# A change to a kernel

A Trainium2 kernel in raw Bass. Each change is traced through the code before it is run; then its result is given, and at the end why.

## The inputs

From the reference program:

~~~python
kernel_name = 'mk_gnn_resnorm_d2_gnn_r32_08b7fe'
_drawn_inputs = setup_inputs
def setup_inputs(seed: int=0):
    np.random.seed(seed)
    _w = jnp.asarray
    def _rec_inputs():
        import jax
        import jax.numpy as jnp
        _gk = jax.random.key(seed)
        x = -0.0002117 + 1 * jax.random.normal(jax.random.fold_in(_gk, 1), (3125, 256), jnp.float32)
        src = jax.random.randint(jax.random.fold_in(_gk, 2), (50000,), 0, 3125, jnp.int32)
        dst = jnp.minimum((3125 * jax.random.uniform(jax.random.fold_in(_gk, 3), (50000,)) ** 2.0).astype(jnp.int32), 99999)
        _o = jnp.argsort(dst, stable=True)
        src = src[_o]
        dst = dst[_o]
        edge_weight = jax.random.uniform(jax.random.fold_in(_gk, 12), (50000,), jnp.float32, 0.0, 1)
        return (x, src, dst, edge_weight)
    x, src, dst, edge_weight = _rec_inputs()
    def _L0_gnn_setup():
        import jax, jax.numpy as jnp
        import numpy as np
        N_NODES = 3125
        N_EDGES = 50000
        IN_FEATS = 256
        OUT_FEATS = 256
        key = jax.random.key(seed)
        k_h, k_norm, k_w, k_b, k_src, k_dst = jax.random.split(key, 6)
        stdv = 1.0 / np.sqrt(OUT_FEATS)
        return {'h': jax.random.normal(k_h, (N_NODES, IN_FEATS), dtype=jnp.float32), 'sym_norm': jax.random.uniform(k_norm, (N_EDGES,), dtype=jnp.float32), 'W': jax.random.uniform(k_w, (IN_FEATS, OUT_FEATS), dtype=jnp.float32, minval=-stdv, maxval=stdv), 'b': jax.random.uniform(k_b, (OUT_FEATS,), dtype=jnp.float32, minval=-stdv, maxval=stdv), 'src': jax.random.randint(k_src, (N_EDGES,), 0, N_NODES, dtype=jnp.int32), 'dst': jax.random.randint(k_dst, (N_EDGES,), 0, N_NODES, dtype=jnp.int32)}
    _L0_gnn_all = _L0_gnn_setup()
    _L0_gnn_in = {k: v for k, v in _L0_gnn_all.items() if k in ('W', 'b')}
    del _L0_gnn_all
    def _L1_gnn_setup():
        import jax, jax.numpy as jnp
        import numpy as np
        N_NODES = 50000
        N_EDGES = 25000
        HIDDEN = 256
        K_HOP = 3
        key = jax.random.key(seed)
        k1, k2, k3, k4 = jax.random.split(key, 4)
        x = jax.random.normal(k1, (N_NODES, HIDDEN), dtype=jnp.float32)
        W = jax.random.normal(k2, (K_HOP, HIDDEN, HIDDEN), dtype=jnp.float32) / jnp.sqrt(HIDDEN).astype(jnp.float32)
        b = jnp.zeros((K_HOP, HIDDEN), dtype=jnp.float32)
        src = jax.random.randint(k3, (N_EDGES,), 0, N_NODES, dtype=jnp.int32)
        dst = jax.random.randint(k4, (N_EDGES,), 0, N_NODES, dtype=jnp.int32)
        return {'x': x, 'W': W, 'b': b, 'src': src, 'dst': dst}
    _L1_gnn_all = _L1_gnn_setup()
    _L1_gnn_in = {k: v for k, v in _L1_gnn_all.items() if k in ('W', 'b')}
    del _L1_gnn_all
    return {'x': x, 'src': src, 'dst': dst, 'edge_weight': edge_weight, 'L0_gnn_W': _L0_gnn_in['W'], 'L0_gnn_b': _L0_gnn_in['b'], 'L1_gnn_W': _L1_gnn_in['W'], 'L1_gnn_b': _L1_gnn_in['b']}
def setup_inputs(seed=0):
    import zlib
    import numpy as np
    out = dict(_drawn_inputs(seed))
    spreads = {'L1_gnn_b': (0.0, 0.1)}
    factors = {'L0_gnn_b': 2.893}
    for name, (base, spread) in spreads.items():
        noise = np.random.default_rng([zlib.crc32(name.encode()), seed]).standard_normal(out[name].shape)
        drawn = base * np.exp(spread * noise) if base else spread * noise
        out[name] = jnp.asarray(drawn.astype(out[name].dtype))
    for name, factor in factors.items():
        out[name] = (out[name] * factor).astype(out[name].dtype)
    return out
~~~

## The kernel

This version passes the check below. Parts that the changes do not touch are left out, as marked.

~~~python
import concourse.bass as bass
from concourse import mybir
from contextlib import ExitStack
F32 = mybir.dt.float32
F16 = mybir.dt.float16
BF16 = mybir.dt.bfloat16
I32 = mybir.dt.int32
ALU = mybir.AluOpType
ACT = mybir.ActivationFunctionType
AX = mybir.AxisListType
P = 128
N, D, E = 3125, 256, 50000
HOPS = 3
NT = -(-N // P)
NLAST = N - (NT - 1) * P
NPAD = NT * P
HALVES = D // P
PARTS = 3
BC = 2
UB = 4
UC = UB * BC
NU = -(-E // (P * UC))
CH = NU * UC
SETS = 2
NPAIRS = NU // 2
assert NU == 2 * NPAIRS + 1
NB = NU * UB
W = 64
WB = 32
WA = 16
ND = 1536
GC = 512
GD = ND // GC
AW = ND + WA
ACCW = NPAD + W
MN = NT * WA
LEAD = 9
DENSE_UNITS = 11
HOP_UNITS = 15
ROW_BLOCKS = 6
FIRST = NU - HOP_UNITS
EVACS = (4, 8, DENSE_UNITS)
CHOOSE = 3
REST = 24
TAILS = {8: (0, 2), 9: (2, 5), 10: (5, 8), 11: (8, 12), 12: (12, 17), 13: (17, 21), 14: (21, REST)}
EARLY_TILES = 8
LATE_UNITS = 12
LOOP_UNITS = NU - LATE_UNITS
LOOP_PAIRS = LOOP_UNITS // 2
assert LOOP_UNITS == 2 * LOOP_PAIRS + 1
LATE_TAILS = {1: (0, 2), 2: (2, 4), 3: (4, 6), 4: (6, 8), 5: (8, 10), 6: (10, 12), 7: (12, 15), 8: (15, 18),
              9: (18, 20), 10: (20, 21), 11: (21, 22)}
LATE_REST = 24
LAG = 3
CHUNKS = -(-E // P)
assert CHUNKS > CH - BC
COUNTED = 3
REST_1 = 22
DEGREES = {6: (0, 8), 10: (8, 16), 11: (16, 19), 12: (19, 21), 13: (21, 22)}
SCALED = [*DEGREES.values(), (REST_1, NT)]
PADU = 2
HEAD = 21
PAD_DST = 8000
EXACT = 256.0
BEHIND = 1
HALF = UB // 2
LINE = 32
def settled(i, b):
    tiles = max([hi for u, (lo, hi) in [*TAILS.items(), *DEGREES.items()] if u <= i], default=0)
    return tiles - 1 if i == HOP_UNITS - 1 and b < HALF else tiles
def needed(u, b):
    late = [hi for i, (lo, hi) in LATE_TAILS.items() if LOOP_UNITS + i <= u + 1]
    return max([settled(u - FIRST, b), *late, (LATE_REST if b >= HALF else LATE_REST - 1) if u == NU - 1 else 0])
def late_tails(i, b):
    lo, hi = LATE_TAILS.get(i, (0, 0))
    return [lo + k for k in range(hi - lo) if k * (2 if hi - lo == 2 else 1) == b]
def tails_in(f, i):
    lo, hi = TAILS.get(i, (0, 0))
    return lo, min(hi, REST_1) if f == 1 else hi
def tails_at(f, i, blocks):
    lo, hi = tails_in(f, i)
    return [lo + k for k in range(hi - lo) if min(k + int(i == DENSE_UNITS), UB - 1) in blocks]
def slots_of(b, u=0):
    return [k for k in range(b * BC, (b + 1) * BC) if u * UC + k < CHUNKS]
NEED_STEPS = [n for n in range(NB) if n == 0 or needed(*divmod(n, UB)) > needed(*divmod(n - 1, UB))]
SPREAD = 16
EPS = 1e-5
def gnn_program(nc, x, src_c, dst_c, wt_c, dst_r, w0, b0, w1, b1, out):
    ctx = ExitStack()
    with ctx:
        def sb(name, shape, dt):
            return ctx.enter_context(nc.sbuf_tensor(name, shape, dt))
        def ps(name, shape):
            return ctx.enter_context(nc.psum_tensor(name, shape, F32))
        def sem(name):
            return ctx.enter_context(nc.semaphore(name))
        stat_d = nc.dram_tensor("stat_d", (2, CH), F32).ap()
        x1_d = nc.dram_tensor("x1_d", (NPAD, D), F32).ap()
        hp_d = [nc.dram_tensor(f"hp_d{i}", (NPAD, PARTS * D), BF16).ap() for i in range(2)]
# ... lines 100 to 108 left out
        KEY, SRCR, LOC, WT, SRCT = range(5)
# ... lines 110 to 132 left out
        A = sb("A", [P, NT, AW], BF16)
# ... lines 134 to 140 left out
        IN_ROWS = ROW_BLOCKS * BC * PARTS * D // 2 // D
# ... lines 142 to 146 left out
        def in_hp(shape, dt):
            at[0] = -(-at[0] // LINE) * LINE
            size = 1
            for n in shape[1:]:
                size *= n
            size *= 2 if dt in (F32, I32) else 1
            view = hp_flat[0:shape[0], at[0]:at[0] + size]
            at[0] += size
            return view if dt is BF16 else view.bitcast(dt)
        RD = BC * BC * P
# ... lines 157 to 180 left out
        def row_slot(p, k):
            n = p * UC + k
            return rows_f[:, n * D:n * D + D]
        def row_of(n, k):
            return n % ROW_BLOCKS * BC + k % BC
# ... lines 186 to 195 left out
        def xp_of(f):
            return xp_mid if 0 < f < HOPS else xp
        def vv_of(f):
            return vv_mid if 0 < f < HOPS else vv
# ... lines 200 to 203 left out
        psA = [ps(f"psA{i}", [P, 2 * GC]) for i in range(2)]
        psG = ps("psG", [P, GC])
        psH = ps("psH", [P, GC])
        psW = [ps(f"psW{i}", [P, GC]) for i in range(2)]
        hist = psH[:, 0:NT]
        def share_bank(f, i):
            return psG if i == 0 else psH
        def share(f, b):
            at = (b % 2) * HALVES * W
            bank = share_bank(f, b // 2) if f or b < 2 else psW[b - 2]
            return bank[:, at:at + HALVES * W].rearrange("p (h d) -> p h d", h=HALVES)
        def share_deg(f, b):
            at = 2 * HALVES * W + (b % 2) * W
            return share_bank(f, b // 2)[0:1, at:at + W]
# ... lines 218 to 229 left out
        s_dve = sem("s_dve")
# ... lines 231 to 241 left out
        s_csum = sem("s_csum")
# ... lines 243 to 245 left out
        s_path = sem("s_path")
        s_turn = sem("s_turn")
        HOP_LANDED = [sem(f"hop_landed{g}") for g in range(ROW_BLOCKS)]
        def landed_by(f, n):
            own = [16 * len(slots_of(m % UB, FIRST + m // UB)) for m in range(n % ROW_BLOCKS, HOP_UNITS * UB, ROW_BLOCKS)]
            return (f - 1) * sum(own) + sum(own[:n // ROW_BLOCKS + 1])
        def phase_sems(f):
            first, last, name = f == 0, f == HOPS, f"f{f}"
            def only(use, what):
                return sem(f"{name}_{what}") if use else None
# ... lines 256 to 280 left out
        S = [phase_sems(f) for f in range(HOPS + 1)]
        EARLY = {
# ... lines 283 to 287 left out
            "degs": sem("early_degs"),
        }
        LATE = {
# ... lines 291 to 295 left out
        def tile_rows(t):
            return NLAST if t == NT - 1 else P
        def even_parts(t):
            even = tile_rows(t) // SPREAD * SPREAD
            return [r for r in ((0, even), (even, tile_rows(t))) if r[0] < r[1]]
        def rounds_of(eng):
            return eng.value_load(scal[0:1, 0:1], min_val=1, max_val=NPAD // WA + 1)
        def build_pairs_of(eng):
            return eng.value_load(scal[0:1, 1:2], min_val=1, max_val=NPAIRS)
        def loop_pairs_of(eng):
            return eng.value_load(scal[0:1, 2:3], min_val=LOOP_PAIRS, max_val=NPAIRS)
        def loop_units_of(eng):
            return eng.value_load(scal[0:1, 3:4], min_val=LOOP_UNITS - 1, max_val=NU * (NPAD // WA + 1))
        def extra_rounds_of(eng):
            return eng.value_load(scal[0:1, 4:5], min_val=0, max_val=NPAD // WA + 1)
        def first_block_loops(eng, unit, ahead=None, after_first=None, after_build=None, after_loops=None):
# ... lines 312 to 314 left out
            nbu = 2 * nbp + 1
            def pair(m, j, build):
                for p in (1, 0):
                    u = 2 * m + 2 - p
                    use = j * NPAIRS + m if p else j * (NPAIRS + 1) + m + 1
                    unit(u, p, use, j * NU + u, j * nbu + u if build else None, j * (2 * NPAIRS) + u)
            with eng.Fori(0, rounds) as j:
# ... lines 322 to 326 left out
                with eng.Fori(0, nbp) as m:
                    pair(m, j, True)
                if after_build:
                    after_build(j * nbu + nbu, nbu)
                eng.wait_ge(s_scal, 2)
                npl = loop_pairs_of(eng)
                with eng.If(nbp < npl):
                    with eng.Fori(nbp, npl) as m:
                        pair(m, j, False)
                if after_loops:
                    after_loops(j, npl)
        def loop_end(eng):
            return eng.snap(loop_units_of(eng) * UB)
        def free_at(first, q, b):
            return q * UB + UB + b + 1 if first else q * UB + b + 1
        def build_banks(b):
            return [psA[b % 2][:, c * GC:c * GC + MN] for c in range(BC)]
        def col_sum(g):
            return (psA[1][0:1, 0:GC], psA[1][0:1, GC:2 * GC], psH[0:1, 0:GC])[g]
        def lin_bank(f, t):
            if f == 0 and t >= LATE_REST:
                return psW[t % 2][:, 0:D]
            return psA[int(f > 0 and t >= EARLY_TILES)][:, (t % 2) * GC:(t % 2) * GC + D]
        def turned(lo, hi):
            return psA[0][:, GC + lo:GC + hi]
        def psD(g, h):
            return psA[g][:, h * GC:(h + 1) * GC] if g < 2 else psW[h][:, :]
        OPEN0, CLOSE0 = 12, 4
        PER0 = OPEN0 + CLOSE0
        CLEARS = 3
        ADDA = 1 + (UB - 1) * BC
        block = ctx.enter_context(nc.Block())
        @block.sync
        def _(sp):
            sp.dma_start(drow_i[:, :], dst_r).then_inc(s_inr, 16)
            sp.dma_start(src[:, 0:CH], src_c).then_inc(s_src, 16)
            sp.dma_start(dst_i[:, :], dst_c).then_inc(s_in, 16)
            sp.dma_start(wt[:, :], wt_c).then_inc(s_in, 16)
            sp.wait_ge(s_srow, 1)
            sp.dma_start(stat_d.rearrange("k (p j) -> p k j", j=BC * BC), srow[:, :, :]).then_inc(s_sd, 16)
            sp.wait_ge(s_sd, 16)
            sp.dma_start(stat[:, :, :], stat_d.unsqueeze(0).to_broadcast([P, 2, CH])).then_inc(s_st, 16)
            sp.dma_start(W0[:, :, :], w0.rearrange("(h p) n -> p h n", p=P)).then_inc(s_wts, 16)
            sp.dma_start(b0s[:, :], b0.unsqueeze(0).to_broadcast([P, D])).then_inc(s_wts, 16)
            sp.dma_start(b1s[:, :, :], b1.unsqueeze(0).to_broadcast([P, HOPS, D])).then_inc(s_wts, 16)
            for f in range(HOPS + 1):
# ... lines 373 to 377 left out
                def load(t):
                    k, n = t % depth, P if last else tile_rows(t)
                    if t >= depth:
                        sp.wait_ge(s["free"], t - depth + 1)
                    if t == NT - 1 and f == 0:
                        sp.wait_ge(s_const, 2)
                    sp.dma_start(slots[0:n, k, :], source[t * P:t * P + n, :]).then_inc(s["xin"][k], 16)
# ... lines 385 to 387 left out
                for step in range(NT + 3):
                    t = step
                    if (f == 0 or last) and t < NT:
# ... lines 391 to 395 left out
                        else:
                            sp.wait_ge(s["nrm"], t + 1)
                            for lo, hi in even_parts(t):
                                sp.dma_start(out[t * P + lo:t * P + hi, :],
                                             xp[lo:hi, t % 4, :]).then_inc(s["out"][t % 4], 16)
                    t = step - 3
                    if not last and t >= 0:
                        sp.wait_ge(s["low"], t + 1)
                        sp.dma_start(hp_d[f % 2][t * P:(t + 1) * P, :],
# ... lines 405 to 415 left out
        def _(pool):
# ... lines 417 to 426 left out
            def gather_unit(p, q, j):
                for b in range(UB):
                    pool.wait_ge(S[0]["staged"], (q + SETS * j) * UB + b + 1)
                    pool.sem_inc(s_tick, 1)
                    for c in range(BC):
                        k = b * BC + c
                        at = p * UC + k
                        pool.indirect_dma_start(row_slot(p, k), None, x,
                                                bass.IndirectOffsetOnAxis(ap=stage[:, at:at + 1], axis=0)
                                                ).then_inc(S[0]["landed"][p][b], 16)
            for p in range(SETS):
                gather_unit(p, p, 0)
            for lo, hi in zip(NEED_STEPS, [*NEED_STEPS[1:], NB]):
                pool.memset(need[:, lo:hi], float(needed(*divmod(lo, UB)) * P)).then_inc(s_need, 1)
            pool.wait_ge(s_scal, 1)
            with pool.Fori(0, rounds_of(pool)) as j:
# ... lines 443 to 451 left out
            for i in range(LATE_UNITS):
                u = LOOP_UNITS + i
                p = u % 2
                for b, k in [(b, k) for b in range(UB) for k in slots_of(b, u)]:
# ... lines 456 to 461 left out
                    pool.indirect_dma_start(row_slot(p, k), None, x,
                                            bass.IndirectOffsetOnAxis(ap=src[:, u * UC + k:u * UC + k + 1], axis=0)
                                            ).then_inc(LATE["landed"][p][b], 16)
            pool.wait_ge(s_path, 1)
            extra = extra_rounds_of(pool)
            for f in range(1, HOPS + 1):
# ... lines 468 to 473 left out
                def hop_gather(r, n, k, column):
                    pool.indirect_dma_start(rows[:, row_of(n, k), :], None, hp_d[(f - 1) % 2],
                                            bass.IndirectOffsetOnAxis(ap=column, axis=0)
                                            ).then_inc(r["landed"][n % ROW_BLOCKS], 16)
# ... lines 478 to 499 left out
        def _(act):
# ... lines 501 to 503 left out
            nc.scalar.copy(acc[:, :, :].rearrange("p h n -> p (h n)"),
                           zcol[:, 0:1].to_broadcast([P, HALVES * ACCW])).then_inc(S[0]["added"], 1)
            def evacuate(b, n):
                act.wait_ge(s_adda, n * BC + 1)
                for c, bank in enumerate(build_banks(b)):
                    act.wait_ge(s_bld, n * BC + c + 1 + UC)
                    nc.scalar.copy(share_a[:, b * BC + c, :], bank).then_inc(s_evac, 1)
            def stage_block(u, p, b):
                at = p * UC + b * BC
                nc.scalar.copy(stage[:, at:at + BC],
                               src[:, bass.ds(u * UC + b * BC, BC)]).then_inc(S[0]["staged"], 1)
            def first_unit(u, p, use, q, qb, late):
                for b in range(UB):
                    if qb is not None:
                        evacuate(b, qb * UB + b)
                    if b == 0:
                        columns_of_next(u, p, q)
                    if b >= BEHIND:
                        stage_next(u, p, q, b - BEHIND)
                    elif not isinstance(u, int):
                        stage_next(u - 1, (p - 1) % SETS, q - 1, b + UB - BEHIND)
            def columns_of_next(u, p, q):
                if not isinstance(u, int):
                    act.wait_ge(S[0]["hot"], q * UB)
                nc.scalar.copy(unit_tabs[(p + 1) % SETS][:, :, :].rearrange("p i c -> p (i c)"),
                               edge_mem[:, bass.ds(u * 5 * UC + 5 * UC, 5 * UC)]).then_inc(s_unit, 1)
            def stage_next(u, p, q, b):
                act.wait_ge(S[0]["done"], q * UB + (SETS * UB + b + 1))
                stage_block(u + SETS, p, b)
            def stage_rest(j, loop_groups):
                last = loop_groups * SETS
                for b in range(UB - BEHIND, UB):
                    stage_next(last, 0, j * NU + last, b)
            def clear():
                for bank in (psG, *psW):
                    nc.scalar.copy(bank[:, :], zcol[:, 0:1].to_broadcast([P, GC])).then_inc(s_clear, 1)
            def open_round(j):
                with act.If(j > 0):
# ... lines 542 to 562 left out
            def tail(f, steps):
# ... lines 564 to 566 left out
                for t in steps:
# ... lines 568 to 572 left out
                    if not last and 0 <= a < NT:
# ... lines 574 to 579 left out
                        nc.scalar.activation(hp[:, a, 0, :], xp[:, a % 4, :], ACT.Relu if f else ACT.Copy,
                                             scale=scale).then_inc(s["vhi"], 1)
                    m = t - 2
                    if not last and 0 <= m < NT:
# ... lines 584 to 589 left out
            tail(0, range(NT + 2))
            act.wait_ge(s_path, 1)
            extra = extra_rounds_of(act)
            for f in range(1, HOPS + 1):
                s = S[f]
                def stage_early(i, b):
                    nc.scalar.copy(stage[:, b * BC:(b + 1) * BC],
                                   src[:, bass.ds(i * UC + b * BC, BC)]).then_inc(EARLY["staged"], 1)
# ... lines 598 to 609 left out
                for t in range(NT + 2):
                    for g, (lo, hi) in enumerate(SCALED):
                        if f == 1 and lo == t:
                            act.wait_ge(s_deg, g + 2)
                            nc.scalar.activation(norm[:, 1, lo:hi], norm[:, 1, lo:hi], ACT.Sqrt).then_inc(s_norm, 1)
                    tail(f, [t])
        @block.vector
        def _(dve):
            chain = [0]
            def start(ins):
                chain[0] += 1
                ins.then_inc(s_dve, 1)
                return chain[0]
            def link(ins):
                dve.wait_ge(s_dve, start(ins))
# ... lines 625 to 628 left out
            def v(name, *args, **kw):
                link(ops[name](*args, **kw))
            def by_unit(tab):
                return tab[:, :].rearrange("p (u c) -> p u c", c=UC)
            def column(i):
                return edge_tab[:, :, i, :]
            def per_chunk(tab):
                return tab[:, :].unsqueeze(2).to_broadcast([P, NB, BC])
            def per_block(tab):
                return tab[:, :].rearrange("p (b c) -> p b c", c=BC)
# ... lines 639 to 699 left out
            def open_block(j):
                with dve.If(j > 0):
                    first_close(j * NU)
                    run_chain(S[0]["round"], j * PER0, close_first)
                run_chain(S[0]["round"], j * PER0 + CLOSE0, open_first)
                dve.wait_ge(s_clear, j * CLEARS + CLEARS)
                dve.sem_inc(s_tick, 1)
            def plan_late(j):
                dve.wait_ge(s_need, len(NEED_STEPS))
                with dve.If(j < 1):
                    for step in plan:
                        link(step())
                    dve.sem_inc(s_scal, 1)
            def run_chain(chained, done, steps):
                for i, make in enumerate(steps):
                    make().then_inc(chained, 1)
                    dve.wait_ge(chained, done + i + 1)
                dve.sem_inc(s_tick, 1)
# ... lines 718 to 763 left out
            def starts(tab, at, n, most):
                _, regs = nc.values_load_multi_w_load_instructions(
                    tab[0:1, bass.ds(at, n)], engines=[mybir.EngineType.DVE], min_val=0, max_val=most,
                    skip_runtime_bounds_check_because="the starts are clamped to it")
                return regs
            def add_gather(b, gst, q, width):
                dve.wait_ge(S[0]["done"], q * UB + (SETS - 1) * UB + (1 if b < 2 else b) + 1)
                dve.wait_ge(S[0]["added"], q * UB + b + 1)
                win = acc[:, :, bass.ds(gst[b], width)]
                vec.tensor_tensor(win, win, share(0, b)[:, :, 0:width], ALU.add).then_inc(S[0]["added"], 1)
            def add_build(b, c, ast, n):
                dve.wait_ge(s_evac, n * BC + c + 1 + 2 * BC)
                dve.wait_ge(s_adda, n * BC + c + ADDA)
                win = A[:, :, bass.ds(ast[b * BC + c], WA)]
                vec.tensor_tensor(win, win, share_a[:, b * BC + c, :].rearrange("p (q d) -> p q d", d=WA),
                                  ALU.add).then_inc(s_adda, 1)
            def count_late(u, p):
                def spread(tab, n):
                    at = tab[:, bass.ds(u * COUNTED - COUNTED, COUNTED)]
                    return at.unsqueeze(2).to_broadcast([P, COUNTED, n])
                vec.tensor_tensor(hot_l[p][:, :, :], iotr[:, :].unsqueeze(1).to_broadcast([P, COUNTED, P]),
                                  spread(late_r, P), ALU.is_equal)
                vec.tensor_tensor(hot_lq[p][:, :, 0:NT], iotr[:, 0:NT].unsqueeze(1).to_broadcast([P, COUNTED, NT]),
                                  spread(late_q, NT), ALU.is_equal).then_inc(s_late, 1)
# ... lines 788 to 795 left out
                def gather_add(b):
                    if adds:
                        add_gather(b, gst, q, width)
                def build_add(b, c):
                    if builds:
                        add_build(b, c, ast, (qb - 1) * UB + b)
# ... lines 802 to 807 left out
                    def spread(i, n):
                        return unit_tab[:, i, c0:c0 + BC].unsqueeze(2).to_broadcast([P, BC, n])
# ... lines 810 to 844 left out
            def close_build(qb, nbu):
                ast = starts(atab, nbu * UC, UC, ND)
                for b in range(UB):
                    for c in range(BC):
                        add_build(b, c, ast, (qb - 1) * UB + b)
            def first_close(q):
                gst = starts(gtab, NU * UB, UB, NPAD)
                for b in range(UB):
                    add_gather(b, gst, q, W)
# ... lines 854 to 857 left out
            def source_norms():
                dve.wait_ge(s_hist, 1)
                v("ts", norm[:, 0, :], hist, 1.0, None, ALU.max)
                vec.reciprocal(norm[:, 0, :], norm[:, 0, :]).then_inc(s_deg, 1)
                v("red", viol[:, :], hist, axis=AX.X, op=ALU.max)
                vec.tensor_scalar(viol[:, :], viol[:, :], EXACT, None, ALU.is_gt).then_inc(s_viol, 1)
            def first_sparse():
                v("ts", bt0[:, :], uidx[:, :], float(1 - NU), None, ALU.add)
                v("red", bt1[:, :], per_block(stat[:, 1, :]), axis=AX.X, op=ALU.max)
                v("stt", bt1[:, :], bt1[:, :], float(ND), bt0[:, :], ALU.is_ge, ALU.mult)
                v("red", scf[:, 2:3], bt1[:, :], axis=AX.X, op=ALU.min)
                v("ts", scf[:, 2:3], scf[:, 2:3], float(NU - 1), float(FIRST), ALU.add, ALU.is_ge)
            def choose_path():
                dve.wait_ge(s_vsum, 1)
                v("ts", thr[:, 1:2], psH[:, P:P + 1], 0.0, None, ALU.is_equal)
                v("ts", thr[:, 0:1], thr[:, 1:2], float(ND), None, ALU.mult)
                v("tt", scf[:, 2:3], scf[:, 2:3], thr[:, 1:2], ALU.mult)
                v("stt", scf[:, 2:3], scf[:, 0:1], 1.0, scf[:, 2:3], ALU.is_equal, ALU.mult)
                v("tt", scf[:, 2:3], scf[:, 2:3], scf[:, 3:4], ALU.mult)
                v("ts", scf[:, 2:3], scf[:, 2:3], -1.0, 1.0, ALU.mult, ALU.add)
                v("tt", scf[:, 2:3], scf[:, 2:3], scf[:, 0:1], ALU.mult)
                vec.tensor_copy(scal[:, 4:5], scf[:, 2:3]).then_inc(s_path, 1)
            def tail(f, steps):
                s = S[f]
# ... lines 882 to 944 left out
            reset_gather = [
                lambda: vec.tensor_reduce(gbase[:, :], per_block(stat[:, 0, :]), axis=AX.X, op=ALU.min)]
            next_gather = [
                lambda: vec.tensor_scalar(gbase[:, :], gbase[:, :], float(W), float(NPAD), ALU.add, ALU.min)]
            park = [lambda: vec.memset(gbase[:, :], float(NPAD))]
            PERH = len(select) + len(next_gather)
            def late_add(i, b, gst):
                n = (1 if b < 2 else b) + 1
                if i == 0:
                    dve.wait_ge(S[0]["done"], end + (2 * UB + n))
                    dve.wait_ge(S[0]["added"], end + (UB + b + 1))
                else:
                    dve.wait_ge(LATE["done"], i * UB - UB + n)
                    dve.wait_ge(LATE["added"], i * UB - UB + b)
                win = acc[:, :, bass.ds(gst[b], W)]
                vec.tensor_tensor(win, win, share(0, b), ALU.add).then_inc(LATE["added"] if i else S[0]["added"], 1)
            for i in range(LATE_UNITS):
# ... lines 962 to 966 left out
                    gst = starts(late_gtab, i * UB - UB, UB, NPAD)
                for b in range(UB):
                    if i < SETS:
                        dve.wait_ge(S[0]["done"], end + (i * UB + UB + b + 1))
                    else:
                        dve.wait_ge(LATE["done"], (i - SETS) * UB + b + 1)
                    for k in slots_of(b, u):
                        last = vec.tensor_scalar(hot_w[p][:, k, :], iotw[:, :], edge_tab[:, u, LOC, k:k + 1],
                                                 edge_tab[:, u, WT, k:k + 1], ALU.is_equal, ALU.mult)
                    last.then_inc(LATE["hot"], 1)
                    for n in {0: (0, 1), 1: (2,), 2: (3,)}.get(b, ()):
                        late_add(i, n, gst)
                    behind = i * UB + b - LAG
                    if behind >= 0:
                        tail(0, late_tails(*divmod(behind, UB)))
                if i == 0:
                    source_norms()
                    first_sparse()
                if i == 3:
                    choose_path()
                if i == 5:
                    for step in (*reset_gather, *select):
                        link(step())
            gst = starts(late_gtab, LATE_UNITS * UB - UB, UB, NPAD)
            for b in range(UB):
                late_add(LATE_UNITS, b, gst)
                if b == HALF:
                    tail(0, range(LATE_REST - 2, LATE_REST))
            tail(0, range(LATE_REST, NT + 3))
            dve.wait_ge(s_norm, 1)
            dve.wait_ge(s_path, 1)
            extra = extra_rounds_of(dve)
            def hots(r, u, pair):
                at = u * UC + pair * BC
                n = 2 * BC
                vec.tensor_tensor(hot_1[:, pair * BC:pair * BC + n, :],
                                  iotr[:, 0:W].unsqueeze(1).to_broadcast([P, n, W]),
                                  dsel_all[:, bass.ds(at, n)].unsqueeze(2).to_broadcast([P, n, W]),
                                  ALU.is_equal).then_inc(r["hot"], 1)
            def hots_first(r, u):
                for pair in (0, 2):
                    hots(r, u, pair)
            hots_first(S[1], FIRST)
            for k in range(4):
                dve.wait_ge(S[0]["out"][k], 16 * len(range(k, NT, 4)))
            dve.wait_ge(S[0]["low"], NT)
            v("set", indeg[:, ND:], 0.0)
            dve.wait_ge(s_csum, 1)
            for g in range(GD):
                last = vec.tensor_scalar(indeg[:, g * GC:(g + 1) * GC], col_sum(g), thr[0:1, 1:2], None, ALU.mult)
            last.then_inc(s_ind, 1)
            dve.wait_ge(s_ind, 1)
            for f in range(1, HOPS + 1):
                s = S[f]
                def hop_unit(r, u, q, between=None):
                    gst = starts(gtab, u * UB + UB, UB, NPAD)
                    for pair in (0, 2):
                        dve.wait_ge(r["done"], q * UB + UB + pair + 2)
                        for b in (pair, pair + 1):
                            dve.wait_ge(r["added"], q * UB + UB + b)
                            win = acc[:, :, bass.ds(gst[b], W)]
                            vec.tensor_tensor(win, win, share(f, b), ALU.add).then_inc(r["added"], 1)
                            if f == 1:
                                dve.wait_ge(r["degs"], q * UB + UB + b)
                                win = indeg[:, bass.ds(gst[b], W)]
                                vec.tensor_tensor(win, win, share_deg(f, b), ALU.add).then_inc(r["degs"], 1)
                        if not isinstance(u, int) or u + 1 < NU:
                            hots(r, u + 1, pair)
                        if between:
                            between(pair)
                def scale(g):
                    lo, hi = SCALED[g]
                    dve.wait_ge(s_turn, g + 1)
                    v("ts", norm[:, 1, lo:hi], turned(lo, hi), 1.0, None, ALU.max)
                    vec.reciprocal(norm[:, 1, lo:hi], norm[:, 1, lo:hi]).then_inc(s_deg, 1)
                def tail_steps(steps):
                    for t in steps:
                        for g, (lo, hi) in enumerate(SCALED):
                            if f == 1 and lo == t:
                                dve.wait_ge(s_norm, g + 2)
                        tail(f, [t])
                def open_adds(r):
                    dve.sem_inc(r["added"], UB)
                    if f == 1:
                        dve.sem_inc(r["degs"], UB)
                def dense_out(g, to):
                    dve.wait_ge(s["added"], to * UB + UB)
                    dve.wait_ge(s["dense"], g + 1)
                    for h in range(HALVES):
                        win = acc[:, h, g * GC:(g + 1) * GC]
                        vec.scalar_tensor_tensor(win, psD(g, h), thr[:, 1:2], win, ALU.mult,
                                                 ALU.add).then_inc(s["aggr"], 1)
                    dve.wait_ge(s["aggr"], (g + 1) * HALVES)
                dve.wait_ge(s["clear"], NT if f == 1 else 2)
                with dve.If(extra > 0):
                    if f == 1:
                        open_adds(EARLY)
                    run_chain(s["round"], 0, reset_gather)
                    with dve.Fori(0, extra) as j:
                        run_chain(s["round"], j * PERH + 1, select)
                        hots_first(EARLY, 0)
                        with dve.Fori(0, NU) as i:
                            hop_unit(EARLY, i, extra * ((f - 1) * NU) + j * NU + i)
                        run_chain(s["round"], j * PERH + 1 + len(select), next_gather)
                    run_chain(s["round"], extra * PERH + 1, park + select)
                    dve.wait_ge(EARLY["added"], extra * (f * NU * UB) + UB)
                    if f == 1:
                        dve.wait_ge(EARLY["degs"], extra * (NU * UB) + UB)
                        hots_first(EARLY, FIRST)
                    dve.sem_inc(s_tick, 1)
                open_adds(s)
                if f > 1:
                    hots_first(s, FIRST)
                for i in range(HOP_UNITS):
                    def between(pair):
                        tail_steps(tails_at(f, i, (UB - 1,) if pair else range(UB - 1)))
                        if f == 1 and pair and i in DEGREES:
                            scale(SCALED.index(DEGREES[i]))
                    hop_unit(s, FIRST + i, i, between)
                    if i + 1 in EVACS:
                        dense_out(EVACS.index(i + 1), i + 1)
                if f == 1:
                    scale(len(SCALED) - 1)
                tail_steps(range(REST_1 if f == 1 else REST, NT + 3))
        @block.tensor
        def _(pe):
            mm = nc.tensor.matmul
            pe.wait_ge(s_const, 2)
            mm(psH[:, 0:P], zeros[:, :], zeros[:, :], start=True, stop=False)
            pe.sem_inc(s_bld, UC)
            pe.sem_inc(S[0]["done"], SETS * UB)
            def first_round(j):
                pe.wait_ge(s_clear, j * CLEARS + CLEARS)
                pe.wait_ge(S[0]["added"], j * NU * UB + (UB + 1))
            def first_unit(u, p, use, q, qb, late):
                s = S[0]
                first = isinstance(u, int)
                for b in range(UB):
                    slots = range(b * BC, (b + 1) * BC)
                    if b == UB - 1 and late is not None:
                        pe.wait_ge(s_late, late)
                        for c in range(COUNTED):
                            mm(hist, hot_l[p][:, c, :], hot_lq[p][:, c, 0:NT], start=False, stop=False)
                    pe.wait_ge(s["hot"], q * UB + b + 1)
                    for k in slots:
                        mm(hist, hot_r[p][:, k, :], hot_q[p][:, k, :], start=False, stop=False)
                    if qb is not None:
                        for k, bank in zip(slots, build_banks(b)):
                            pe.wait_ge(s_evac, qb * UC + k + 1)
                            mm(bank, hot_r[p][:, k, :], hot_m[:, k, :], start=True, stop=True).then_inc(s_bld, 1)
                    pe.wait_ge(s["landed"][p][b], (use * 16 + 16) * BC)
                    if not first and b != 1:
                        pe.wait_ge(s["added"], q * UB + (UB - 2 + max(b, 1)))
                    width = W if qb is None else WB
                    for h in range(HALVES):
                        for k in slots:
                            last = mm(share(0, b)[:, h, 0:width], row_slot(p, k)[:, h * P:(h + 1) * P],
# ... lines 1124 to 1129 left out
            def lin(f, t, last_step):
                s = S[f]
                if f == 1 and t == 0:
                    pe.wait_ge(s_wts, 64)
                if t >= 2:
                    pe.wait_ge(s["free"] if f in (0, HOPS) else s["nrm"], t - 1)
                for h in range(HALVES):
                    lhs = acc[:, h, t * P:(t + 1) * P]
                    rhs = W1[:, f - 1, h, :] if f else W0[:, h, :]
                    last = mm(lin_bank(f, t), lhs, rhs, start=h == 0, stop=last_step and h == HALVES - 1)
                return last
            def late_block(i, b):
# ... lines 1142 to 1147 left out
                elif b != 1:
                    pe.wait_ge(LATE["added"], i * UB - UB + max(b, 1) + 1)
                for h in range(HALVES):
                    for k in slots:
                        last = mm(share(0, b)[:, h, :], row_slot(p, k)[:, h * P:(h + 1) * P], hot_w[p][:, k, :],
                                  start=k == slots[0], stop=k == slots[-1])
                last.then_inc(LATE["done"], 1)
            def column_sums(lo, hi):
                for n in range(lo, hi):
                    g, t = divmod(n, NT)
                    last = mm(col_sum(g), ones_h[:, 0:1], A[:, t, g * GC:(g + 1) * GC],
                              start=t == 0, stop=t == NT - 1)
                return last
            summed = 0
            for i in range(LATE_UNITS):
                for b in range(UB):
                    late_block(i, b)
                    if i == 1 and b == 0:
                        pe.wait_ge(s_wts, 48)
                        pe.wait_ge(s_adda, rounds * (build_pairs * (2 * UC) + UC) + ADDA)
                        pe.wait_ge(S[0]["added"], end + (2 * UB + 1))
                        pe.wait_ge(s_viol, 1)
                        mm(psH[:, P:P + 1], ones[:, :], viol[:, :], start=True, stop=True).then_inc(s_vsum, 1)
                    for t in late_tails(i, b):
                        if b == 0 and i > 1:
                            pe.wait_ge(LATE["added"], i * UB - UB)
                        lin(0, t, True).then_inc(S[0]["lin"], 1)
                    if i == LATE_UNITS - 1 and b == HALF:
                        pe.wait_ge(LATE["added"], i * UB)
                        lin(0, LATE_REST - 2, True).then_inc(S[0]["lin"], 1)
                        pe.wait_ge(LATE["added"], i * UB + HALF)
                        lin(0, LATE_REST - 1, True).then_inc(S[0]["lin"], 1)
                    if b % 2 and i >= 1:
                        tiles = len(range(*LATE_TAILS[i]))
                        to = min(summed + (0 if tiles > 2 else 2 + b // 2 if tiles == 2 else 4), (GD - 1) * NT)
                        if summed < to and (b < UB - 1 or i < LATE_UNITS - 1):
                            column_sums(summed, to)
                            summed = to
            pe.wait_ge(LATE["added"], LATE_UNITS * UB)
            for t in range(LATE_REST, NT):
                lin(0, t, True).then_inc(S[0]["lin"], 1)
            pe.wait_ge(s_path, 1)
            column_sums(summed, GD * NT).then_inc(s_csum, 1)
            extra = extra_rounds_of(pe)
            for f in range(1, HOPS + 1):
                s = S[f]
                prev = S[f - 1]
                def gather_block(r, q, e, n, landed, u=0):
                    b = n % UB
                    slots = slots_of(b, u)
                    pe.wait_ge(r["landed"][n % ROW_BLOCKS], landed)
                    if b % 2 == 0:
                        pe.wait_ge(r["hot"], e * 2 + b // 2 + 1)
                        pe.wait_ge(r["added"], q * UB + b + 2)
                        if f == 1:
                            pe.wait_ge(r["degs"], q * UB + b + 2)
                    if f == 1:
                        for k in slots:
                            mm(share_deg(f, b), ones_h[:, 0:1], hot_1[:, k, :],
                               start=k == slots[0], stop=k == slots[-1])
                    for h in range(HALVES):
                        for k in slots:
                            for part in range(PARTS):
# ... lines 1211 to 1215 left out
                def gather_unit(r, q, e):
                    landed = pe.snap((q * 16 + 16) * BC)
                    for b in range(UB):
                        gather_block(r, q, e, b, landed)
                def dense_tile(n):
                    g, t = divmod(n, NT)
                    if g == 0:
                        pe.wait_ge(prev["low"], t + 1)
                    if n == NT and f == 1:
                        pe.wait_ge(s_ind, 1)
                    if n == NT and f > 1:
                        pe.wait_ge(prev["nrm"], NT)
                    if n == (GD - 1) * NT and f == 1:
                        pe.wait_ge(prev["free"], NT)
                    for part in range(PARTS):
                        for h in range(HALVES):
                            last = mm(psD(g, h), hp[:, t, part, h * P:(h + 1) * P], A[:, t, g * GC:(g + 1) * GC],
                                      start=t == 0 and part == 0, stop=t == NT - 1 and part == PARTS - 1)
                    if t == NT - 1:
                        last.then_inc(s["dense"], 1)
# ... lines 1236 to 1246 left out
                pe.sem_inc(s["done"], UB)
                for n in range(LEAD):
                    dense_tile(n)
                at = LEAD
                def turn(g):
                    lo, hi = SCALED[g]
                    for t in range(lo, hi):
                        last = mm(turned(t, t + 1), indeg[:, t * P:(t + 1) * P], ones[0:1, 0:1], start=True, stop=True)
                    last.then_inc(s_turn, 1)
                for i in range(HOP_UNITS):
                    for b in range(UB):
                        u = FIRST + i
                        n = i * UB + b
                        gather_block(s, i, i, n, landed_by(f, n), u)
                        to = min(LEAD + (i * UB + b + 1) * (GD * NT - LEAD) // (DENSE_UNITS * UB), GD * NT)
                        for n in range(at, to):
                            dense_tile(n)
                        at = to
                        for t in tails_at(f, i, (b,)):
                            if t == tails_in(f, i)[0]:
                                pe.wait_ge(s["aggr"], (min((tails_in(f, i)[1] - 1) * P // GC, GD - 1) + 1) * HALVES)
                                pe.wait_ge(s["added"], i * UB + UB)
                            if t == REST - 1:
                                pe.wait_ge(s["added"], i * UB + UB + HALF)
                            lin(f, t, True).then_inc(s["lin"], 1)
                    if f == 1 and i in DEGREES:
                        if i < DENSE_UNITS - 1:
                            pe.wait_ge(s["aggr"], HALVES)
                        else:
                            pe.wait_ge(s["nrm"], EARLY_TILES)
                        pe.wait_ge(s["degs"], i * UB + UB)
                        turn(SCALED.index(DEGREES[i]))
                pe.wait_ge(s["added"], HOP_UNITS * UB + UB)
                if f == 1:
                    pe.wait_ge(s["degs"], HOP_UNITS * UB + UB)
                    turn(len(SCALED) - 1)
                for t in range(REST_1 if f == 1 else REST, NT):
                    lin(f, t, True).then_inc(s["lin"], 1)
def kernel(x, src, dst, edge_weight, L0_gnn_W, L0_gnn_b, L1_gnn_W, L1_gnn_b):
    import numpy as np
    import concourse.bacc as bacc
    from concourse.bass_utils import run_bass_kernel_spmd
    def padded(a, fill):
        return np.concatenate([np.asarray(a), np.full(CH * P - E, fill, np.asarray(a).dtype)])
    def columns(a):
        return np.ascontiguousarray(a.reshape(CH, P).T)
    dst_p = padded(dst, PAD_DST)
    arrays = {
        "x": np.ascontiguousarray(x),
        "src_c": columns(padded(src, 0)),
        "dst_c": columns(dst_p),
        "wt_c": columns(padded(edge_weight, 0)),
        "dst_r": np.ascontiguousarray(dst_p.reshape(NB // BC, BC * BC * P)),
        "w0": np.ascontiguousarray(L0_gnn_W),
# ... lines 1301 to 1305 left out
    ins = [nc.dram_tensor(k + "_in", a.shape, mybir.dt.from_np(a.dtype), kind="ExternalInput").ap()
           for k, a in arrays.items()]
    out = nc.dram_tensor("out_0", (N, D), F32, kind="ExternalOutput").ap()
# ... lines 1309 to 1312 left out
~~~

## The check

Each version is built for the chip and then run in the instruction-level simulator with its race detector on. The run must end, and the outputs must be finite and agree with the reference within bounds. A version can fail by a data race, a semaphore race, a deadlock, NaN or inf, wrong values, a read of memory that it has not written, or a refusal by the build. The simulator fills memory that was never written with NaN and refuses most reads of bytes that still belong to an earlier tile.

## Change 1, to the kernel above

~~~diff
--- before.py
+++ after.py
@@ -55,8 +55,8 @@
 CHUNKS = -(-E // P)
 assert CHUNKS > CH - BC
 COUNTED = 3
-REST_1 = 22
-DEGREES = {6: (0, 8), 10: (8, 16), 11: (16, 19), 12: (19, 21), 13: (21, 22)}
+REST_1 = 24
+DEGREES = {6: (0, 8), 10: (8, 16), 11: (16, 19), 12: (19, 21), 13: (21, 22), HOP_UNITS - 1: (22, REST_1)}
 SCALED = [*DEGREES.values(), (REST_1, NT)]
 PADU = 2
 HEAD = 21
@@ -982,7 +982,7 @@
                 if i == 0:
                     source_norms()
                     first_sparse()
-                if i == 3:
+                if i == CHOOSE:
                     choose_path()
                 if i == 5:
                     for step in (*reset_gather, *select):
@@ -1079,8 +1079,12 @@
                     hots_first(s, FIRST)
                 for i in range(HOP_UNITS):
                     def between(pair):
-                        tail_steps(tails_at(f, i, (UB - 1,) if pair else range(UB - 1)))
-                        if f == 1 and pair and i in DEGREES:
+                        last_unit = i == HOP_UNITS - 1
+                        for t in tails_at(f, i, (UB - 1,) if pair else range(UB - 1)):
+                            if f == 1 and last_unit and t == DEGREES[i][0]:
+                                scale(SCALED.index(DEGREES[i]))
+                            tail_steps([t])
+                        if f == 1 and pair and i in DEGREES and not last_unit:
                             scale(SCALED.index(DEGREES[i]))
                     hop_unit(s, FIRST + i, i, between)
                     if i + 1 in EVACS:
@@ -1179,15 +1183,19 @@
                         lin(0, LATE_REST - 1, True).then_inc(S[0]["lin"], 1)
                     if b % 2 and i >= 1:
                         tiles = len(range(*LATE_TAILS[i]))
-                        to = min(summed + (0 if tiles > 2 else 2 + b // 2 if tiles == 2 else 4), (GD - 1) * NT)
+                        to = min(summed + (2 if tiles > 2 else 4), (GD if i > CHOOSE else GD - 1) * NT)
                         if summed < to and (b < UB - 1 or i < LATE_UNITS - 1):
-                            column_sums(summed, to)
+                            if to > (GD - 1) * NT >= summed:
+                                pe.wait_ge(s_path, 1)
+                            last = column_sums(summed, to)
                             summed = to
+                            if summed == GD * NT:
+                                last.then_inc(s_csum, 1)
+            assert summed == GD * NT
             pe.wait_ge(LATE["added"], LATE_UNITS * UB)
             for t in range(LATE_REST, NT):
                 lin(0, t, True).then_inc(S[0]["lin"], 1)
             pe.wait_ge(s_path, 1)
-            column_sums(summed, GD * NT).then_inc(s_csum, 1)
             extra = extra_rounds_of(pe)
             for f in range(1, HOPS + 1):
                 s = S[f]
@@ -1262,6 +1270,9 @@
                         for n in range(at, to):
                             dense_tile(n)
                         at = to
+                        if f == 1 and i == HOP_UNITS - 1 and b == HALF:
+                            pe.wait_ge(s["degs"], i * UB + UB + HALF)
+                            turn(SCALED.index(DEGREES[i]))
                         for t in tails_at(f, i, (b,)):
                             if t == tails_in(f, i)[0]:
                                 pe.wait_ge(s["aggr"], (min((tails_in(f, i)[1] - 1) * P // GC, GD - 1) + 1) * HALVES)
@@ -1269,7 +1280,7 @@
                             if t == REST - 1:
                                 pe.wait_ge(s["added"], i * UB + UB + HALF)
                             lin(f, t, True).then_inc(s["lin"], 1)
-                    if f == 1 and i in DEGREES:
+                    if f == 1 and i in DEGREES and i < HOP_UNITS - 1:
                         if i < DENSE_UNITS - 1:
                             pe.wait_ge(s["aggr"], HALVES)
                         else:
~~~

### Trace

1. The diff, hunk by hunk.
   - Constants: `REST_1` 22→24 and a new `DEGREES[14] = (22, 24)`. `SCALED` then has seven groups, ending (21,22), (22,24), (24,25). This touches `tails_in`, `settled`, `turned` columns, `s_turn`, `s_deg`, `s_norm`.
   - DVE late loop: `i == 3` becomes `i == CHOOSE`.
   - DVE `between`: in unit 14 of f=1, `scale(5)` runs before tail step 22. The end-of-unit scale is skipped there.
   - PE late loop: a new pace for `column_sums`, a wait on `s_path`, and the `s_csum` increment moved inside. Banks psA[1] and psH.
   - PE hop loop: `turn(5)` at block b=2 of unit 14 behind a `degs` wait. Bank psA[0], second half.
   - PE: the end-of-unit turn is limited to `i < HOP_UNITS - 1`.

2. `CHOOSE = 3`, so the DVE hunk with `if i == CHOOSE` alters nothing.

3. Column-sum counts. NT=25, GD=3, so 75 products. Work is done at b=1 and b=3, with 4 products each, or 2 where the unit has three tiles (i=7, 8). After i=1: 8; i=2: 16; i=3: 24; i=4: 32; i=5: 40; i=6: 48; i=7: 50 then 52; i=8: 56; i=9: 64; i=10: 72; i=11, b=1: min(76, 75)=75. At i=11, b=3 nothing remains. `assert summed == GD * NT` holds, and `last.then_inc(s_csum, 1)` is issued once, on the product n=74. The lower limit of 50 for i≤3 never binds.

4. Is psH free when group 2 begins? `col_sum(2)` is `psH[0:1, 0:GC]`, which also holds `hist` and the column `psH[:, P:P+1]`. Product n=50 is issued at i=7, b=3, where summed=50 and to=52. `to > (GD - 1) * NT >= summed` is 52>50>=50, so `pe.wait_ge(s_path, 1)` is issued. `s_path` is incremented by the last instruction of `choose_path`; its psH read and both `hist` reads precede it on DVE, and `link` or the later chain waits on them. At i=7, b=1 (48→50) only n=48 and 49 run, both in group 1. Group 2 therefore starts after every reader of psH.

5. Can that wait hang? DVE reaches `choose_path` after late unit 3, needing `LATE["done"]` for units before that, lin products of those tiles, and `s_vsum`, which PE issues at i=1, b=0. PE is at i=7 by then and has issued all of it. No cycle.

6. Is group 2 disturbed while it stays open from i=7 to i=11? A matmul with `start` in the same bank and quadrant would clear its bits, as the Trainium skill's PSUM page states. Between those points PE writes `share(0, b)` in psG and psW, and `lin(0, t)` for t<24 in psA[0]. The vsum matmul in psH was at i=1. Groups 0 and 1 have the two banks of psA[1] to themselves. Part of `late_block` is left out; its printed matmuls go to `share(0, b)`.

7. DVE reads the sums after `s_csum`, which now comes earlier. What could PE overwrite in between? `lin(0, 24)` uses psW[0]. Dense group 0 uses psA[0]. Dense group 1 (psA[1]) waits at n=NT for `s_ind`, incremented after the three reads. The f=1 gather into psG/psH waits `r["added"]` ≥2 at q=0, b=0, which needs `open_adds`, issued by DVE after `s_ind`. All reads are covered. Completion of n=74 also covers groups 0 and 1, since MATMULs complete in program order per the Trainium skill's TensorE page.

8. Tails of unit 14 at f=1. `tails_in(1, 14)` is (21, min(24, 24)). `tails_at` gives t=21 at b=0, 22 at b=1, 23 at b=2. DVE's `between(0)` covers blocks 0 to 2: step 21, then `scale(5)`, step 22, step 23. `between(2)` has none.

9. Could DVE and PE deadlock here? `scale(5)` waits `s_turn` ≥6; the earlier turns at units 6, 10, 11, 12, 13 make five, so it needs the new turn. PE must first pass:
   - lin 21 and lin 22, the latter waiting `nrm` ≥21, meaning tiles 0 to 20;
   - gather block 2: `hot` ≥ 14*2+1+1=30, and DVE has 2+2*14=30 by the end of unit 13; `added` and `degs` ≥60, reached at 4+14*4;
   - `degs` ≥ 56+4+2=62, reached after pair 0's adds, before `between(0)`.

10. The open question is `nrm` ≥21: which tail step increments it? The tail bodies are left out. The printed unit 10 bounds it: PE waits `nrm` ≥ 8 before `turn(1)`, while DVE has run only steps up to 7 before `scale(1)`, and both DVE step 8 and ACT step 8 are held by that scale (`s_norm`, `s_deg`). As that version ends, tile 7 is normalised by step 7 on either engine. So tile 20 is normalised by step 20 or before, and lin 22 does not depend on step 22. The cycle does not close.

11. After the turn: lin 23 waits `added` ≥62 (present) and `nrm` ≥22, tile 21, from step 21, which precedes `scale(5)`. Step 22 waits `s_norm` ≥7; ACT at t=22 waits `s_deg` ≥7 (one source increment plus six scales), then increments `s_norm` to 7. Counts agree. The last group: `s_turn` 7, `s_deg` 8, `s_norm` 8, with lin and steps starting at 24.

12. Are the degrees of tiles 22 and 23 final at `degs` 62? `settled(14, b)` is 23 for b<2 and 24 for b≥2; the new `DEGREES` entry ends at 24, as `TAILS[14]` does, so `needed` is unchanged. Blocks 2 and 3 start at or above column 3072, while the turn reads columns 2816 to 3071. Only blocks 0 and 1 can still touch tile 23, and 62 covers their completed adds.

13. Bank of the turn: `turned(22, 24)` is in psA[0], second bank. lin for t≥8 is in psA[1], and `nrm` ≥8 was waited at unit 10. `scale(4)` read column 21 and its link ended before unit 14's adds. The last turn waits `degs` ≥64, which DVE reaches only after `scale(5)` has linked its read. No two engines meet in this bank.

14. Weighing. Every added wait has an earlier producer, and the counts match. The riskiest new access is the psH group-2 accumulation during the late units, closed by `pe.wait_ge(s_path, 1)`; the tightest ordering is `scale(5)` inside pair 0, closed by `degs` 62 being reached before it and the `nrm` bound of step 10. The remaining doubt is in the omitted tail lines. The forecast is a pass.

Verdict before the run: it passes the check (chance of passing: 88 in 100).

### Result

The version failed with a data race.

~~~text
PsumBankConflict: PSUM bank conflict (core 0): DVE READ(psA0) and the earlier PE WRITE(psA0) both use PSUM bank 1, partitions 0-31, and nothing orders them: the earlier instruction is PE instruction #2966 and engine DVE is only synchronized with PE instructions through #2950.
Prior Instruction I-12689 :  PE Matmult out=[dt.float32@psA0_set+512:[[1024, 128], [1, 512]]] in=[dt.bfloat16@A_set+3104:[[38800, 128], [1, 512]], dt.bfloat16@hp_set+1664:[[19200, 128], [1, 128]]] start_tensor_calc=False stop_tensor_calc=False tile_size=(128, 128) tile_position=(0, 0) 
Current Instruction I-7793 : DVE TensorScalarPtr wait:S[s_turn]>=7 out=[dt.float32@norm_set+49:[[50, 128], [1, 1]]] in=[dt.float32@psA0_set+536:[[1024, 128], [1, 1]], 1] op0=AluOpType.max reverse0=False op1=AluOpType.bypass reverse1=False apply_transpose=False is_tensor_scalar_addr=False is_scalar_tensor_tensor=False is_tensor_tensor_scan=False negate_second_output=False  update:S[s_dve]++1
~~~

## Trying a fix

The reader is the last `scale`: `s_turn` 7, `norm` offset 49 = 25+24, `psA0` column 536 = `GC`+24. The writer reads `A` at 3104 = 2·1552 and `hp` at 1664 = 2·768+128, so it is `dense_tile(2)`, part 0, h=1. After turn #2950 come two lin matmuls, twelve of tiles 0 and 1, then h=0 and h=1: #2966, in hop f=2. Dense group 0 waits only for `prev["low"]`. With `REST_1 = 22`, the turn preceded `lin(1, 24)`, whose `nrm` 23 wait needed tile 22, scaled after the read. `REST_1 = 24` leaves tile 22 to the earlier group, so that wait no longer covers it. Step 13 missed the next hop. PE must wait for the last reciprocal's `s_deg`, 1+7 = 8, after lin 24 and before f=2.

~~~diff
--- before.py
+++ after.py
@@ -1294,4 +1294,6 @@
                 for t in range(REST_1 if f == 1 else REST, NT):
                     lin(f, t, True).then_inc(s["lin"], 1)
+                if f == 1:
+                    pe.wait_ge(s_deg, len(SCALED) + 1)
 def kernel(x, src, dst, edge_weight, L0_gnn_W, L0_gnn_b, L1_gnn_W, L1_gnn_b):
     import numpy as np
~~~

`scale` links its `turned` read before issuing the reciprocal that raises `s_deg`, so count 8 orders every such read before f=2 writes `psA[0]`. The producer needs `s_turn` 7, which PE has already given, and PE has also issued lin 24, so no cycle appears. Turn 5 and turn 6 are already separated by `degs` 64. The risk left is a fault in f=2 or f=3 that the race hid, but their tail and turn schedule is unchanged. Chance of passing: 90 in 100.

The patched version passed the check.

The run confirms that `pe.wait_ge(s_deg, len(SCALED) + 1)` closes the race; the patched version was not run on a chip. The patch cures the fault and keeps the whole change. It also holds back the first product with h=0, which writes the other bank of `psA[0]`. In the printed code the wait could stand as late as just before the first product with h=1, in `dense_tile(0)` of f=2.

## Why change 1 failed

A wait protects a read only while its count still implies that read. In the passing kernel the last group was (22, 25), so the waits that open tail step 22, `s_norm` on DVE and `s_deg` on ACT, put `nrm` 23, and with it `lin(1, 24)` and hop 2, after the read. Here and in the try, that `nrm` 23 is raised in step 22 or later rests on the tail lines left out.

A run on the chip could go wrong: the Trainium skill's PSUM page states that two engines in one bank and quadrant at the same time raise `PSUM_COLLISION`, and the h=1 products of hop 2, the first of which has `start` set, also change the column being read.

The trace in hindsight. Step 13 ended "No two engines meet in this bank" after looking only at accesses up to the last turn. It did not follow PE's next write to psA[0] across the loop edge into f=2. Step 11 noted "lin and steps starting at 24" without working out what `lin(1, 24)` waits for.

The printed code shows both: `psD(g, h)` for g=0 is psA[0], its `prev["nrm"]` wait comes first at `n == NT`, and, by the bound of step 10, `s["nrm"], t - 1` in `lin` no longer reaches the last group.

Step 14's forecast, and its placing of the remaining doubt in the omitted tail lines, fall with it. The two orderings that it names are closed, and the patched version keeps them unchanged. The counts of 75 column sums, `degs` 62 and `s_turn` 7 hold on recount.

To carry over. When a change moves a boundary between groups that share a buffer, such as a PSUM bank, check which wait used to place the buffer's next writer, including the first writes of the next loop trip, after the last group's read, and recompute whether that wait's count, or another's, still implies that read.
